# A change to a kernel

A Trainium2 kernel in Tile for eight cores. Each change is traced through the code before it is run; then its result is given, and at the end why.

## The inputs

From the reference program:

~~~python
kernel_name = 'mk_adj_preln_d1_adj_r2_0ad647'
_drawn_inputs = setup_float32
def setup_float32(seed: int=0):
    np.random.seed(seed)
    _w = jnp.asarray
    def _rec_inputs():
        import jax
        import jax.numpy as jnp
        _gk = jax.random.key(0)
        x = 7.22e-05 + 1 * jax.random.normal(jax.random.fold_in(_gk, 1), (64, 128, 1024), jnp.float32)
        _a = jax.random.bernoulli(jax.random.fold_in(_gk, 2), 0.0625, (128, 128))
        _a = jnp.logical_or(_a, jnp.swapaxes(_a, -1, -2))
        _a = jnp.logical_or(_a, jnp.eye(128, dtype=bool))
        _af = _a.astype(jnp.float32)
        _af = _af * jax.random.uniform(jax.random.fold_in(_gk, 3), (128, 128), jnp.float32, 0.05, 0.27663)
        adj = _af
        return (x, adj)
    x, adj = _rec_inputs()
    def _L0_gnn_setup():
        import jax, jax.numpy as jnp
        import numpy as np
        N, B, T = (1024, 16, 128)
        key = jax.random.key(0)
        k1, k2, k3, k4 = jax.random.split(key, 4)
        x = jax.random.normal(k1, (B, T, N), dtype=jnp.float32)
        weight = jax.random.normal(k2, (T, T), dtype=jnp.float32) * (1.0 / np.sqrt(T))
        bias = jax.random.normal(k3, (T,), dtype=jnp.float32) * 0.01
        u = jax.random.uniform(k4, (N * N, 2), dtype=jnp.float32, minval=1e-06, maxval=1.0 - 1e-06)
        gumbel = -jnp.log(-jnp.log(u))
        return {'x': x, 'weight': weight, 'bias': bias, 'gumbel': gumbel}
    _L0_gnn_all = _L0_gnn_setup()
    _L0_gnn_in = {k: v for k, v in _L0_gnn_all.items() if k in ('bias', 'gumbel')}
    del _L0_gnn_all
    return {'x': x, 'adj': adj, 'L0_gnn_bias': _L0_gnn_in['bias'], 'L0_gnn_gumbel': _L0_gnn_in['gumbel']}
def setup_float32(seed=0):
    import zlib
    import numpy as np
    out = dict(_drawn_inputs(seed))
    spreads = {}
    factors = {'L0_gnn_bias': 8.0, 'L0_gnn_gumbel': 12.466}
    for name, (base, spread) in spreads.items():
        noise = np.random.default_rng([zlib.crc32(name.encode()), seed]).standard_normal(out[name].shape)
        drawn = base * np.exp(spread * noise) if base else spread * noise
        out[name] = jnp.asarray(drawn.astype(out[name].dtype))
    for name, factor in factors.items():
        out[name] = (out[name] * factor).astype(out[name].dtype)
    return out
def setup_inputs():
    return {k: jnp.asarray(v).astype(jnp.bfloat16) for k, v in setup_float32(0).items()}
~~~

## The kernel

This version passes the check below.

~~~python
import numpy as np
import concourse.bass as bass
from concourse import mybir
from concourse.libnrt import get_dma_mask_from_physical, logical_to_physical_core_id, PhysicalAddress
GROUPS = [list(range(8))]
ACT = mybir.ActivationFunctionType
ALU = mybir.AluOpType
ET = mybir.EngineType
BF = mybir.dt.bfloat16
F32 = mybir.dt.float32
EPS = 1e-5
LN_SCALE = float(2.0 ** 40)
def input_shard_spec():
    return {}
def _core(arm, r):
    return PhysicalAddress.from_phys(logical_to_physical_core_id(arm.logical - arm.logical % 8 + r))
def _engines(mask):
    return bin(mask).count("1")
def _after(tc, inst, dep):
    tc.add_manual_dep(inst.ins, dep.ins.name,
                      mybir.DependencyInfo(mybir.DependencyClass.Sync, mybir.DependencyReason.DATA), reason="order")
def kernel(tc, ins, outs):
    nc = tc.nc
    x, adj, bias, gum = ins["x"], ins["adj"], ins["L0_gnn_bias"], ins["L0_gnn_gumbel"]
    out = outs[0]
    V, S, G, T = nc.vector, nc.scalar, nc.gpsimd, nc.tensor
    ptab = np.arange(128)
    consts = np.zeros((128, 128 + 16 + 8), np.float32)
    consts[:, :128] = np.eye(128)
    consts[ptab, 128 + ptab % 16] = 1.0
    consts[ptab, 144 + ptab // 16] = 1.0
    ctab = nc.inline_tensor(consts)
    pid_s = nc.sync.partition_id()
    gview = gum[:, :].rearrange("(h r e j) two -> h r e (j two)", h=2, r=8, e=64, j=1024)
    keep = tc.alloc_tile_pool(name="keep", bufs=1)
    ps = tc.alloc_tile_pool(name="ps", bufs=1, space=bass.MemoryType.PSUM)
    xb = keep.tile([128, 8, 1024], BF, name="xb")
    xw = keep.tile([128, 8, 1024], BF, name="xw")
    y = [[keep.tile([128, 512], BF, name=f"y{h}_{b}") for b in range(8)] for h in range(2)]
    wall0 = keep.tile([128, 2, 8, 256], BF, name="wall0")
    wall1 = keep.tile([128, 8, 512], BF, name="wall1")
    wps = [keep.tile([128, n, 64], BF, name=f"wp{k}") for k, n in enumerate((4, 4, 8))]
    hb = keep.tile([128, 8, 1024], BF, name="hb")
    wt = keep.tile([128, 128], BF, name="wt")
    wb = keep.tile([128, 8, 128], BF, name="wb")
    mm = keep.tile([128, 1024], BF, name="mm")
    c2 = keep.tile([128, 1024], BF, name="c2")
    w = keep.tile([128, 8, 128], BF, name="w")
    ones = keep.tile([128, 128], BF, name="ones")
    fill = keep.tile([128, 512], BF, name="fill")
    tiny = keep.tile([128, 1], F32, name="tiny")
    lg = keep.tile([128, 129], F32, name="lg")
    dgr = keep.tile([128, 128], F32, name="dgr")
    dgc = keep.tile([128, 1], F32, name="dgc")
    dcn = keep.tile([128, 1, 1], F32, name="dcn")
    dinv_all = keep.tile([128, 8, 1], F32, name="dinv_all")
    bias_f = keep.tile([128, 1], F32, name="bias_f")
    bank = lambda n=512: ps.tile([128, n], F32, tag="bank", bufs=7, name="bank")
    pair = lambda: [bank(), bank()]
    with tc.sbuf_pool(name="early", bufs=1) as early:
        bcol = early.tile([128, 1], BF, name="bcol")
        xt = early.tile([128, 8, 1024], BF, name="xt")
        ct = early.tile([128, 152], F32, name="ct")
        grow = early.tile([128, 1024, 2], BF, name="grow")
        gcol = early.tile([128, 8, 2, 64, 2], BF, name="gcol")
        xa = early.tile([128, 1024], BF, name="xa")
        sta = early.tile([128, 64, 2], F32, name="sta")
        xs = [early.tile([128, 8, 2, 128], BF, name=f"nma{k}") for k in range(4)]
        junk = ps.tile([128, 512], F32, tag="junk", bufs=1, name="junk")
        S.preload_act_table_set("natural_log_exp_and_others")
        gv2 = gum[:, :].rearrange("(h c e h2 r e2) two -> h e c h2 r (e2 two)", h=2, c=8, e=64, h2=2, r=8, e2=64)
        for arm in tc.SwitchCoreId([ET.SP], n=128):
            r = arm.logical % 8
            for bo in range(8):
                nc.sync.dma_start(out=xt[:, bo, :], in_=x[8 * bo:8 * bo + 8, 16 * r:16 * r + 16, :])
                if bo == 1:
                    nc.sync.dma_start(out=ct[:], in_=ctab[:, :])
            for h in range(2):
                nc.sync.dma_start(out=grow[64 * h:64 * h + 64, :, :],
                                  in_=gview[h, r, :, :].rearrange("e (j two) -> e j two", two=2))
            for h in range(2):
                for h2 in range(2):
                    nc.sync.dma_start(out=gcol[64 * h:64 * h + 64, :, h2, :, :].rearrange("p c e two -> p c (e two)"),
                                      in_=gv2[h, :, :, h2, r, :])
            nc.sync.dma_start(out=wt[:], in_=adj[:, :])
            nc.sync.dma_start(out=bcol[:], in_=bias.rearrange("(p a) -> p a", a=1))
        xbl = [nc.sync.dma_start(out=xb[:, 2 * q:2 * q + 2, :],
                                 in_=x[bass.ds(pid_s * 8 + 2 * q, 2), :, :].rearrange("b t n -> t b n"))
               for q in range(4)]
        ident = ct[:, 0:128]
        sel = ct[:, 128:144]
        msk = ct[:, 144:152]
        G.memset(ones[:], 1.0)
        G.memset(fill[:], 1.0)
        epsc = early.tile([128, 1], F32, name="epsc")
        G.memset(epsc[:], EPS)
        lnb = early.tile([128, 1], F32, name="lnb")
        G.memset(lnb[:], float(0.5 * np.log(LN_SCALE)))
        G.memset(tiny[:], 1e-18)
        sel64 = early.tile([128, 16], F32, name="sel64")
        negi = early.tile([128, 1, 128], F32, name="negi")
        with tc.collective(replica_groups=GROUPS, sems=22,
                           shared_outs=[xa[:], sta[:], *[t[:] for t in xs], dinv_all[:], wall0[:], wall1[:]]) as cc, \
                tc.manual_schedule(engines={ET.PE, ET.Activation, ET.DVE, ET.Pool}):
            def busy(n, rhs):
                for _ in range(n):
                    T.matmul(junk[:], lhsT=ones[:], rhs=rhs, start=True, stop=True)
            nmr = early.tile([128, 8, 2], F32, name="nmr")
            var = early.tile([128, 8], F32, name="var")
            lnv = early.tile([128, 8], F32, name="lnv")
            selr = early.tile([128, 8, 16], BF, name="selr")
            drow = early.tile([128, 1024], F32, name="drow")
            dcol = early.tile([128, 8, 128], F32, name="dcol")
            dmin = early.tile([128, 8, 128], F32, name="dmin")
            pav = pair()
            hs = {}
            def total(bo):
                scv = early.tile([128, 1024], BF, name="scv", bufs=2)
                V.tensor_scalar(out=scv[:], in0=xt[:, bo, :], scalar1=-1.0 / 1024, scalar2=0.0,
                                op0=ALU.mult, op1=ALU.add, accum_out=nmr[:, bo, 0:1])
                scr = early.tile([128, 1024], BF, name="scr", bufs=2)
                S.activation(scr[:], xt[:, bo, :], ACT.Square, bias=nmr[:, bo, 0:1], accum_out=var[:, bo:bo + 1])
            def relu(bo, E=V):
                hs[bo] = early.tile([128, 1024], BF, name="h0", bufs=8)
                E.tensor_scalar(out=hs[bo][:], in0=xt[:, bo, :], scalar1=nmr[:, bo, 0:1], scalar2=0.0,
                                op0=ALU.add, op1=ALU.max)
            def rstd(a, z):
                S.activation(lnv[:, a:z], var[:, a:z], ACT.Ln, scale=1.0 / 1024, bias=epsc[:])
                S.activation(nmr[:, a:z, 1], lnv[:, a:z], ACT.Exp, scale=-0.5)
            def average(bo, E):
                E.tensor_scalar(out=selr[:, bo, :], in0=sel64[:], scalar1=nmr[:, bo, 1:2], scalar2=None, op0=ALU.mult)
                for q in range(2):
                    T.matmul(pav[q][0:16, :], lhsT=selr[:, bo, :],
                             rhs=hs[bo][:].rearrange("p (h c e) -> p c h e", h=2, c=8)[:, 4 * q:4 * q + 4],
                             start=(bo == 0), stop=(bo == 7))
            busy(8, fill[:])
            pid_v = nc.vector.partition_id()
            total(0)
            total(1)
            relu(0)
            V.tensor_scalar(out=sel64[:], in0=sel, scalar1=1.0 / 64, scalar2=None, op0=ALU.mult)
            V.tensor_scalar(out=negi[:, 0, :], in0=ident, scalar1=-1e30, scalar2=None, op0=ALU.mult)
            total(2)
            relu(1)
            busy(2, hs[1][:, 0:512])
            total(3)
            rstd(0, 3)
            relu(2)
            busy(2, hs[2][:, 0:512])
            total(4)
            relu(3)
            busy(2, hs[3][:, 0:512])
            total(5)
            relu(4)
            busy(2, hs[4][:, 0:512])
            for bo in range(3):
                average(bo, G)
            rstd(3, 6)
            total(6)
            relu(5)
            st6 = early.tile([128, 2, 6], F32, name="st6")
            for q in range(2):
                V.bn_stats(out=st6[:, q, :], in_=xt[:, 7, 512 * q:512 * q + 512])
            ag = early.tile([128, 2], F32, name="ag")
            V.bn_aggr(out=ag[:], in_=st6[:].rearrange("p a b -> p (a b)"))
            relu(6)
            V.tensor_scalar(out=nmr[:, 7, 0:1], in0=ag[:, 0:1], scalar1=-1.0, scalar2=None, op0=ALU.mult)
            V.tensor_scalar(out=var[:, 7:8], in0=ag[:, 1:2], scalar1=1024.0, scalar2=None, op0=ALU.mult)
            for bo in range(3, 6):
                average(bo, V)
            relu(7)
            rstd(6, 8)
            average(6, V)
            average(7, V)
            gr = grow[:].rearrange("p (h c e) two -> p h c e two", h=2, c=8)
            dr = drow[:].rearrange("p (c h e) -> p h c e", c=8, h=2)
            for h in range(2):
                for q in range(2):
                    G.tensor_tensor(out=dr[:, h, 4 * q:4 * q + 4], in0=gr[:, h, 4 * q:4 * q + 4, :, 1],
                                    in1=gr[:, h, 4 * q:4 * q + 4, :, 0], op=ALU.subtract)
            gc = gcol[:].rearrange("p c h e two -> p c (h e) two")
            def thresholds(qs):
                for q in qs:
                    G.tensor_tensor(out=dcol[:, q], in0=gc[:, q, :, 1], in1=gc[:, q, :, 0], op=ALU.subtract)
            thresholds(range(5))
            V.tensor_tensor(out=drow[:].rearrange("p (c d) -> p c d", c=8)[:, bass.ds(pid_v, 1), :],
                            in0=drow[:].rearrange("p (c d) -> p c d", c=8)[:, bass.ds(pid_v, 1), :], in1=negi[:], op=ALU.add)
            dT = pair()
            for c in range(8):
                T.transpose(out=dT[c // 4][:, 128 * (c % 4):128 * (c % 4) + 128], in_=drow[:, 128 * c:128 * c + 128], identity=ident)
            pay = early.tile([16, 1024], BF, name="pay")
            S.copy(pay[:, 0:512], pav[0][0:16, :])
            evac = V.tensor_copy(out=pay[:, 512:1024], in_=pav[1][0:16, :])
            for q in (2, 3):
                _after(tc, xbl[q], evac)
            inc = cc.remote_dma_broadcast_einops(xa[:], pay[:], remote_sem=cc.sems[0], repeat="R p f -> S (R p) f")
            cc.wait_inc(cc.sems[0], inc, acquire=[xa[:]])
            thresholds(range(5, 8))
            dTv = [t[:].rearrange("p (c d) -> p c d", c=4) for t in dT]
            strhs = early.tile([128, 8, 8, 2], F32, name="strhs")
            for k in range(2):
                V.tensor_tensor(out=strhs[:, :, :, k], in0=nmr[:, :, k].unsqueeze(2).to_broadcast([128, 8, 8]),
                                in1=msk.unsqueeze(1).to_broadcast([128, 8, 8]), op=ALU.mult)
            pst = bank(128)
            T.matmul(pst[0:16, :], lhsT=sel, rhs=strhs[:].rearrange("p a b c -> p (a b c)"), start=True, stop=True)
            pays = early.tile([16, 64, 2], F32, name="pays")
            S.copy(pays[:].rearrange("p a b -> p (a b)"), pst[0:16, :])
            inc = cc.remote_dma_broadcast_einops(sta[:], pays[:], remote_sem=cc.sems[1], repeat="R p b k -> S (R p) b k")
            cc.wait_inc(cc.sems[1], inc, acquire=[sta[:]])
            def minimum(q):
                V.tensor_tensor(out=dmin[:, 4 * q:4 * q + 4], in0=dTv[q], in1=dcol[:, 4 * q:4 * q + 4], op=ALU.min)
            minimum(0)
            minimum(1)
            V.tensor_copy(out=bias_f[:], in_=bcol[:])
            busy(5, fill[:])
            xav = xa[:].rearrange("p (c d) -> p c d", c=8)
            xo = early.tile([128, 1, 128], BF, name="xo")
            V.tensor_copy(out=xo[:], in_=xav[:, bass.ds(pid_v, 1), :])
            xof = xo[:, 0, :]
            sqo = early.tile([128, 128], BF, name="sqo")
            V.tensor_tensor(out=sqo[:], in0=xof, in1=xof, op=ALU.mult)
            pn, pnc = bank(128), bank(8)
            T.matmul(pn[:], lhsT=ones[:], rhs=sqo[:], start=True, stop=True)
            rn = early.tile([128, 136], F32, name="rn")
            def rnorm(dst, src):
                V.tensor_scalar(out=dst, in0=src, scalar1=1e-24, scalar2=None, op0=ALU.max)
                S.activation(dst, dst, ACT.Ln, scale=LN_SCALE)
                S.activation(dst, dst, ACT.Exp, scale=-0.5, bias=lnb[:])
            rnorm(rn[:, 8:136], pn[:])
            sq = early.tile([128, 1024], BF, name="sq")
            V.tensor_tensor(out=sq[:], in0=xa[:], in1=xa[:], op=ALU.mult)
            busy(2, fill[:])
            for c in range(8):
                T.matmul(pnc[:, c:c + 1], lhsT=sq[:, 128 * c:128 * c + 128], rhs=ones[:, 0:1], start=True, stop=True)
            xd = early.tile([128, 128], BF, name="xd")
            V.tensor_tensor(out=xd[:], in0=xof, in1=rn[:, 8:136], op=ALU.mult)
            rnorm(rn[:, 0:8], pnc[:])
            pc = pair()
            pcc = lambda c: pc[c // 4][:, 128 * (c % 4):128 * (c % 4) + 128]
            nm = early.tile([128, 8, 128], BF, name="nm")
            am = early.tile([128, 8, 128], BF, name="am")
            for c in range(8):
                T.matmul(pcc(c), lhsT=xav[:, c, :], rhs=xd[:], start=True, stop=True)
            for c in range(8):
                V.scalar_tensor_tensor(out=nm[:, c, :], in0=pcc(c), scalar=rn[:, c:c + 1],
                                       in1=dmin[:, c, :], op0=ALU.mult, op1=ALU.is_gt)
                if c % 2 == 1:
                    k = c // 2
                    inc = cc.remote_dma_broadcast_einops(xs[k][:], nm[:, 2 * k:2 * k + 2, :],
                                                         remote_sem=cc.sems[2 + k], repeat="R p c f -> S p R c f")
                    cc.wait_inc(cc.sems[2 + k], inc, acquire=[xs[k][:]])
            busy(10, fill[:])
            sto = early.tile([128, 8, 2], F32, name="sto")
            hv = hb[:].rearrange("p b (c d) -> p b c d", c=8)
            amf = am[:].rearrange("p c d -> p (c d)")
            wf = w[:].rearrange("p c d -> p (c d)")
            V.tensor_copy(out=sto[:], in_=sta[:, bass.ds(pid_v * 8, 8), :])
            for b in range(8):
                lastw = G.tensor_scalar(out=wb[:, b, :], in0=wt[:], scalar1=sto[:, b, 1:2], scalar2=None, op0=ALU.mult)
            tc.hold_ready_signals(GROUPS, lastw.ins, stream="land")
            for c in range(8):
                V.scalar_tensor_tensor(out=am[:, c, :], in0=pcc(c), scalar=rn[:, c:c + 1],
                                       in1=dcol[:, c, :], op0=ALU.mult, op1=ALU.is_gt)
            for b in range(8):
                V.tensor_scalar(out=hb[:, b, :].rearrange("p (c h e) -> p h c e", c=8, h=2),
                                in0=xb[:, b, :].rearrange("p (h c e) -> p h c e", h=2, c=8),
                                scalar1=sto[:, b, 0:1], scalar2=0.0, op0=ALU.add, op1=ALU.max)
            pcm = pair()
            def hw(b):
                px = pair()
                for c in range(8):
                    T.matmul(px[c // 4][:, 128 * (c % 4):128 * (c % 4) + 128], lhsT=hv[:, b, c, :], rhs=wb[:, b, :], start=True, stop=True)
                return px
            def hw_out(b, px):
                for q in range(2):
                    S.copy(xw[:, 4 * q:4 * q + 4, 128 * b:128 * b + 128], px[q][:].rearrange("p (c o) -> p c o", c=4))
            def common(k):
                for r in range(8):
                    for c in range(2):
                        T.matmul(pcm[r // 4][:, 128 * (r % 4):128 * (r % 4) + 128], lhsT=xs[k][:, r, c, :], rhs=nm[:, 2 * k + c, :],
                                 start=(k == 0 and c == 0 and r % 4 == 0), stop=(k == 3 and c == 1 and r % 4 == 3))
            common(0)
            busy(1, fill[:])
            common(1)
            hw_out(0, hw(0))
            common(2)
            common(3)
            def gate(q):
                V.scalar_tensor_tensor(out=mm[:, 512 * q:512 * q + 512], in0=pcm[q][:], scalar=1.0,
                                       in1=amf[:, 512 * q:512 * q + 512], op0=ALU.is_gt, op1=ALU.mult)
            for q in range(2):
                gate(q)
                S.square(c2[:, 512 * q:512 * q + 512], pcm[q][:])
            pdg, pdc = bank(128), bank(1)
            px1 = hw(1)
            busy(2, fill[:])
            for q in range(2):
                sl = slice(512 * q, 512 * q + 512)
                V.tensor_tensor(out=wf[:, sl], in0=mm[:, sl], in1=c2[:, sl], op=ALU.mult)
            for cs in ((0, 1, 2, 3), (4, 5, 6, 7)):
                for c in cs:
                    T.matmul(pdc[:], lhsT=w[:, c, :], rhs=ones[:, 0:1], start=(c == 0), stop=(c == 7))
                for c in cs:
                    T.matmul(pdg[:], lhsT=ones[:], rhs=w[:, c, :], start=(c == 0), stop=(c == 7))
            S.activation(lg[:, 128:129], pdc[:], ACT.Ln, bias=tiny[:])
            S.activation(lg[:, 0:128], pdg[:], ACT.Ln, bias=tiny[:])
            S.activation(dgc[:], lg[:, 128:129], ACT.Exp, scale=-0.5)
            S.activation(dgr[:], lg[:, 0:128], ACT.Exp, scale=-0.5)
            V.scalar_tensor_tensor(out=dcn[:, 0, :], in0=pdc[:], scalar=0.0, in1=dgc[:], op0=ALU.is_gt, op1=ALU.mult)
            inc = cc.remote_dma_broadcast_einops(dinv_all[:], dcn[:], remote_sem=cc.sems[18], repeat="R p a f -> S p (R a) f")
            cc.wait_inc(cc.sems[18], inc, acquire=[dinv_all[:]])
            def wnorm(k, c0, c1, e0):
                V.tensor_tensor(out=wps[k][:], in0=w[:, c0:c1, e0:e0 + 64],
                                in1=dgr[:, e0:e0 + 64].unsqueeze(1).to_broadcast([128, c1 - c0, 64]), op=ALU.mult)
            for k in range(2):
                wnorm(k, 4 * k, 4 * k + 4, 0)
                inc = cc.remote_dma_broadcast_einops(wall0[:, k], wps[k][:].rearrange("p c e -> p (c e)"),
                                                     remote_sem=cc.sems[19 + k], repeat="R p f -> S p R f")
                cc.wait_inc(cc.sems[19 + k], inc, acquire=[wall0[:, k]])
            wnorm(2, 0, 8, 64)
            inc = cc.remote_dma_broadcast_einops(wall1[:], wps[2][:].rearrange("p c e -> p (c e)"),
                                                 remote_sem=cc.sems[21], repeat="R p f -> S p R f")
            cc.wait_inc(cc.sems[21], inc, acquire=[wall1[:]])
            hw_out(1, px1)
            for b in range(2, 8):
                hw_out(b, hw(b))
            busy(2, fill[:])
    with tc.sbuf_pool(name="landp", bufs=1) as lp:
        land = [[lp.tile([128, 7, 512], BF, name=f"land{h}_{b}") for b in range(8)] for h in range(2)]
        pieces = [(0, 0, 0, 256), (0, 0, 256, 512)] + [(h, b, 0, 512) for h in range(2) for b in range(8) if (h, b) != (0, 0)]
        with tc.collective(replica_groups=GROUPS, sems=17, stream="land",
                           shared_outs=[l[:] for row in land for l in row]) as cc:
            w0 = wall0[:].rearrange("p k d (c e) -> p k c d e", c=4)
            w1 = wall1[:].rearrange("p d (c e) -> p c d e", c=8)
            po = {}
            def product(h, b):
                po[b % 4] = bank()
                for c in range(8):
                    T.matmul(po[b % 4][:], lhsT=xw[:, c, 128 * b:128 * b + 128],
                             rhs=w1[:, c] if h else w0[:, c // 4, c % 4], start=(c == 0), stop=(c == 7))
            def result(h, b, a, z):
                V.scalar_tensor_tensor(out=y[h][b][:, a:z], in0=po[b % 4][:, a:z], scalar=bias_f[:],
                                       in1=xb[:, b, 512 * h + a:512 * h + z], op0=ALU.add, op1=ALU.add)
            def scale(b):
                for c in range(8):
                    V.tensor_scalar(out=xw[:, c, 128 * b:128 * b + 128], in0=xw[:, c, 128 * b:128 * b + 128],
                                    scalar1=dinv_all[:, c, :], scalar2=None, op0=ALU.mult)
            def gather(ps):
                for arm in tc.SwitchCoreId([ET.Pool], n=128):
                    rank = arm.logical % 8
                    to = _core(arm, 0)
                    if rank != 0:
                        mask = get_dma_mask_from_physical(arm.pa.phys, to.phys)
                        for i in ps:
                            h, b, a, z = pieces[i]
                            cc.remote_dma(land[h][b][:, rank - 1, a:z], y[h][b][:, a:z], remote_sem=cc.sems[i],
                                          pid=to.pnc, routing_id=to.rid, dma_engine_mask=mask)
                    else:
                        cc.wait_entry_barrier(synchronizes=[])
                        n = sum(_engines(get_dma_mask_from_physical(_core(arm, r).phys, arm.pa.phys)) for r in range(1, 8))
                        for i in ps:
                            h, b, a, z = pieces[i]
                            cc.wait_inc(cc.sems[i], n, acquire=[land[h][b][:, :, a:z]])
            with tc.manual_schedule(engines={ET.PE, ET.Activation, ET.DVE}):
                scale(0)
                scale(1)
                for c in range(8):
                    S.mul(xw[:, c, 512:1024], xw[:, c, 512:1024], dinv_all[:, c, :])
                for b in range(4):
                    product(0, b)
                    if b == 0:
                        scale(2)
                        result(0, 0, 0, 256)
                        result(0, 0, 256, 512)
                        scale(3)
                    else:
                        result(0, b, 0, 512)
                for h in range(2):
                    for b in range(8):
                        if h or b > 3:
                            product(h, b)
                            result(h, b, 0, 512)
            gather(range(17))
        ov = out.rearrange("(r b) o n -> b o r n", b=8)
        for arm in tc.SwitchCoreId([ET.SP], n=128):
            if arm.logical % 8 == 0:
                def own(i):
                    h, b, a, z = pieces[i]
                    nc.sync.dma_start(out=out[b, :, 512 * h + a:512 * h + z], in_=y[h][b][:, a:z])
                def rest(i):
                    h, b, a, z = pieces[i]
                    nc.sync.dma_start(out=ov[b, :, 1:8, 512 * h + a:512 * h + z], in_=land[h][b][:, :, a:z])
                own(0)
                own(1)
                for i in range(len(pieces)):
                    rest(i)
                    if i and i + 1 < len(pieces):
                        own(i + 1)
    ps.release()
    keep.release()
~~~

## The check

Each version is built for the chip and then run in the instruction-level simulator with its race detector on. The run must end, and the outputs must be finite and agree with the reference within bounds. A version can fail by a data race, a semaphore race, a deadlock, NaN or inf, wrong values, a read of memory that it has not written, or a refusal by the build. The simulator fills memory that was never written with NaN and refuses most reads of bytes that still belong to an earlier tile. Tile gives a tile its slot at its first write; tiles of one tag take their slots in the order in which the code first writes them, while other ready work may be reordered; a deadlock over slots is found when the kernel is built.

## Change 1, to the kernel above

~~~diff
--- before.py
+++ after.py
@@ -32,11 +32,25 @@
     ctab = nc.inline_tensor(consts)
     pid_s = nc.sync.partition_id()
     gview = gum[:, :].rearrange("(h r e j) two -> h r e (j two)", h=2, r=8, e=64, j=1024)
+    def gather(cc, pieces):
+        for arm in tc.SwitchCoreId([ET.Pool], n=128):
+            rank = arm.logical % 8
+            to = _core(arm, 0)
+            if rank != 0:
+                mask = get_dma_mask_from_physical(arm.pa.phys, to.phys)
+                for src, dst, sem in pieces:
+                    cc.remote_dma(dst[:, rank - 1, :], src, remote_sem=sem,
+                                  pid=to.pnc, routing_id=to.rid, dma_engine_mask=mask)
+            else:
+                cc.wait_entry_barrier(synchronizes=[])
+                n = sum(_engines(get_dma_mask_from_physical(_core(arm, r).phys, arm.pa.phys)) for r in range(1, 8))
+                for src, dst, sem in pieces:
+                    cc.wait_inc(sem, n, acquire=[dst])
     keep = tc.alloc_tile_pool(name="keep", bufs=1)
     ps = tc.alloc_tile_pool(name="ps", bufs=1, space=bass.MemoryType.PSUM)
     xb = keep.tile([128, 8, 1024], BF, name="xb")
     xw = keep.tile([128, 8, 1024], BF, name="xw")
-    y = [[keep.tile([128, 512], BF, name=f"y{h}_{b}") for b in range(8)] for h in range(2)]
+    y = [[None if h == b == 0 else keep.tile([128, 512], BF, name=f"y{h}_{b}") for b in range(8)] for h in range(2)]
     wall0 = keep.tile([128, 2, 8, 256], BF, name="wall0")
     wall1 = keep.tile([128, 8, 512], BF, name="wall1")
     wps = [keep.tile([128, n, 64], BF, name=f"wp{k}") for k, n in enumerate((4, 4, 8))]
@@ -55,6 +69,8 @@
     dcn = keep.tile([128, 1, 1], F32, name="dcn")
     dinv_all = keep.tile([128, 8, 1], F32, name="dinv_all")
     bias_f = keep.tile([128, 1], F32, name="bias_f")
+    land00 = keep.tile([128, 7, 512], BF, name="land0_0")
+    y00 = [keep.tile([128, 256], BF, name=f"y0_0{k}") for k in range(2)]
     bank = lambda n=512: ps.tile([128, n], F32, tag="bank", bufs=7, name="bank")
     pair = lambda: [bank(), bank()]
     with tc.sbuf_pool(name="early", bufs=1) as early:
@@ -99,8 +115,8 @@
         G.memset(tiny[:], 1e-18)
         sel64 = early.tile([128, 16], F32, name="sel64")
         negi = early.tile([128, 1, 128], F32, name="negi")
-        with tc.collective(replica_groups=GROUPS, sems=22,
-                           shared_outs=[xa[:], sta[:], *[t[:] for t in xs], dinv_all[:], wall0[:], wall1[:]]) as cc, \
+        with tc.collective(replica_groups=GROUPS, sems=24,
+                           shared_outs=[xa[:], sta[:], *[t[:] for t in xs], dinv_all[:], wall0[:], wall1[:], land00[:]]) as cc, \
                 tc.manual_schedule(engines={ET.PE, ET.Activation, ET.DVE, ET.Pool}):
             def busy(n, rhs):
                 for _ in range(n):
@@ -142,17 +158,17 @@
             V.tensor_scalar(out=negi[:, 0, :], in0=ident, scalar1=-1e30, scalar2=None, op0=ALU.mult)
             total(2)
             relu(1)
-            busy(2, hs[1][:, 0:512])
+            busy(3, hs[1][:, 0:512])
             total(3)
             rstd(0, 3)
             relu(2)
-            busy(2, hs[2][:, 0:512])
+            busy(3, hs[2][:, 0:512])
             total(4)
             relu(3)
-            busy(2, hs[3][:, 0:512])
+            busy(3, hs[3][:, 0:512])
             total(5)
             relu(4)
-            busy(2, hs[4][:, 0:512])
+            busy(3, hs[4][:, 0:512])
             for bo in range(3):
                 average(bo, G)
             rstd(3, 6)
@@ -318,83 +334,69 @@
                                                      remote_sem=cc.sems[19 + k], repeat="R p f -> S p R f")
                 cc.wait_inc(cc.sems[19 + k], inc, acquire=[wall0[:, k]])
             wnorm(2, 0, 8, 64)
-            inc = cc.remote_dma_broadcast_einops(wall1[:], wps[2][:].rearrange("p c e -> p (c e)"),
-                                                 remote_sem=cc.sems[21], repeat="R p f -> S p R f")
-            cc.wait_inc(cc.sems[21], inc, acquire=[wall1[:]])
-            hw_out(1, px1)
-            for b in range(2, 8):
-                hw_out(b, hw(b))
-            busy(2, fill[:])
-    with tc.sbuf_pool(name="landp", bufs=1) as lp:
-        land = [[lp.tile([128, 7, 512], BF, name=f"land{h}_{b}") for b in range(8)] for h in range(2)]
-        pieces = [(0, 0, 0, 256), (0, 0, 256, 512)] + [(h, b, 0, 512) for h in range(2) for b in range(8) if (h, b) != (0, 0)]
-        with tc.collective(replica_groups=GROUPS, sems=17, stream="land",
-                           shared_outs=[l[:] for row in land for l in row]) as cc:
             w0 = wall0[:].rearrange("p k d (c e) -> p k c d e", c=4)
             w1 = wall1[:].rearrange("p d (c e) -> p c d e", c=8)
-            po = {}
-            def product(h, b):
-                po[b % 4] = bank()
-                for c in range(8):
-                    T.matmul(po[b % 4][:], lhsT=xw[:, c, 128 * b:128 * b + 128],
-                             rhs=w1[:, c] if h else w0[:, c // 4, c % 4], start=(c == 0), stop=(c == 7))
-            def result(h, b, a, z):
-                V.scalar_tensor_tensor(out=y[h][b][:, a:z], in0=po[b % 4][:, a:z], scalar=bias_f[:],
-                                       in1=xb[:, b, 512 * h + a:512 * h + z], op0=ALU.add, op1=ALU.add)
             def scale(b):
                 for c in range(8):
                     V.tensor_scalar(out=xw[:, c, 128 * b:128 * b + 128], in0=xw[:, c, 128 * b:128 * b + 128],
                                     scalar1=dinv_all[:, c, :], scalar2=None, op0=ALU.mult)
-            def gather(ps):
-                for arm in tc.SwitchCoreId([ET.Pool], n=128):
-                    rank = arm.logical % 8
-                    to = _core(arm, 0)
-                    if rank != 0:
-                        mask = get_dma_mask_from_physical(arm.pa.phys, to.phys)
-                        for i in ps:
-                            h, b, a, z = pieces[i]
-                            cc.remote_dma(land[h][b][:, rank - 1, a:z], y[h][b][:, a:z], remote_sem=cc.sems[i],
-                                          pid=to.pnc, routing_id=to.rid, dma_engine_mask=mask)
-                    else:
-                        cc.wait_entry_barrier(synchronizes=[])
-                        n = sum(_engines(get_dma_mask_from_physical(_core(arm, r).phys, arm.pa.phys)) for r in range(1, 8))
-                        for i in ps:
-                            h, b, a, z = pieces[i]
-                            cc.wait_inc(cc.sems[i], n, acquire=[land[h][b][:, :, a:z]])
+            def first(p0, cs):
+                for c in cs:
+                    for q in p0:
+                        T.matmul(po0[q][:], lhsT=xw[:, c, 0:128], rhs=w0[:, c // 4, c % 4, 4 * q:4 * q + 4],
+                                 start=(c == 0), stop=(c == 7))
+            hw_out(1, px1)
+            scale(0)
+            scale(1)
+            for b in (2, 3):
+                hw_out(b, hw(b))
+            po0 = [bank(256), bank(256)]
+            first((0, 1), range(4))
+            hw_out(4, hw(4))
+            first((0,), range(4, 8))
+            first((1,), range(4, 8))
+            for q in range(2):
+                V.scalar_tensor_tensor(out=y00[q][:], in0=po0[q][:], scalar=bias_f[:], in1=xb[:, 0, 256 * q:256 * q + 256],
+                                       op0=ALU.add, op1=ALU.add)
+            scale(2)
+            gather(cc, [(y00[q][:], land00[:, :, 256 * q:256 * q + 256], cc.sems[22 + q]) for q in range(2)])
+            inc = cc.remote_dma_broadcast_einops(wall1[:], wps[2][:].rearrange("p c e -> p (c e)"),
+                                                 remote_sem=cc.sems[21], repeat="R p f -> S p R f")
+            cc.wait_inc(cc.sems[21], inc, acquire=[wall1[:]])
+            for b in range(5, 8):
+                hw_out(b, hw(b))
+    with tc.sbuf_pool(name="landp", bufs=1) as lp:
+        pieces = [(h, b) for h in range(2) for b in range(8)][1:]
+        land = {p: lp.tile([128, 7, 512], BF, name="land%d_%d" % p) for p in pieces}
+        with tc.collective(replica_groups=GROUPS, sems=15, stream="land", shared_outs=[t[:] for t in land.values()]) as cc:
+            def product(h, b):
+                po = bank()
+                for c in range(8):
+                    T.matmul(po[:], lhsT=xw[:, c, 128 * b:128 * b + 128],
+                             rhs=w1[:, c] if h else w0[:, c // 4, c % 4], start=(c == 0), stop=(c == 7))
+                V.scalar_tensor_tensor(out=y[h][b][:], in0=po[:], scalar=bias_f[:],
+                                       in1=xb[:, b, 512 * h:512 * h + 512], op0=ALU.add, op1=ALU.add)
             with tc.manual_schedule(engines={ET.PE, ET.Activation, ET.DVE}):
-                scale(0)
-                scale(1)
                 for c in range(8):
                     S.mul(xw[:, c, 512:1024], xw[:, c, 512:1024], dinv_all[:, c, :])
-                for b in range(4):
-                    product(0, b)
-                    if b == 0:
-                        scale(2)
-                        result(0, 0, 0, 256)
-                        result(0, 0, 256, 512)
+                for h, b in pieces:
+                    product(h, b)
+                    if (h, b) == (0, 1):
                         scale(3)
-                    else:
-                        result(0, b, 0, 512)
-                for h in range(2):
-                    for b in range(8):
-                        if h or b > 3:
-                            product(h, b)
-                            result(h, b, 0, 512)
-            gather(range(17))
+            gather(cc, [(y[h][b][:], land[h, b][:], cc.sems[i]) for i, (h, b) in enumerate(pieces)])
         ov = out.rearrange("(r b) o n -> b o r n", b=8)
         for arm in tc.SwitchCoreId([ET.SP], n=128):
             if arm.logical % 8 == 0:
-                def own(i):
-                    h, b, a, z = pieces[i]
-                    nc.sync.dma_start(out=out[b, :, 512 * h + a:512 * h + z], in_=y[h][b][:, a:z])
-                def rest(i):
-                    h, b, a, z = pieces[i]
-                    nc.sync.dma_start(out=ov[b, :, 1:8, 512 * h + a:512 * h + z], in_=land[h][b][:, :, a:z])
-                own(0)
-                own(1)
-                for i in range(len(pieces)):
-                    rest(i)
-                    if i and i + 1 < len(pieces):
-                        own(i + 1)
+                for q in range(2):
+                    nc.sync.dma_start(out=out[0, :, 256 * q:256 * q + 256], in_=y00[q][:])
+                for q in range(2):
+                    nc.sync.dma_start(out=ov[0, :, 1:8, 256 * q:256 * q + 256], in_=land00[:, :, 256 * q:256 * q + 256])
+                    h, b = pieces[q]
+                    nc.sync.dma_start(out=out[b, :, 512 * h:512 * h + 512], in_=y[h][b][:])
+                for i, (h, b) in enumerate(pieces):
+                    nc.sync.dma_start(out=ov[b, :, 1:8, 512 * h:512 * h + 512], in_=land[h, b][:])
+                    if i + 2 < len(pieces):
+                        h, b = pieces[i + 2]
+                        nc.sync.dma_start(out=out[b, :, 512 * h:512 * h + 512], in_=y[h][b][:])
     ps.release()
     keep.release()
~~~

### Trace

1. The diff, hunk by hunk.
 (a) `gather(cc, pieces)` becomes a helper taking (src, dst, sem) triples.
 (b) `y[0][0]` becomes None. `land00` (7168 B) and two `y00` tiles (512 B each) join `keep`.
 (c) The first collective takes `sems=24` and gains `land00[:]` in `shared_outs`.
 (d) Four `busy(2, hs[..])` become `busy(3, ..)`.
 (e) The block-0 product, `scale(0)` to `scale(2)` and the gather of `y00` move into the first collective, ahead of the wall1 broadcast. `po0` takes two `bank` slots.
 (f) The second collective has `sems=15`, 15 pieces and a dict `land`.
 (g) The SP stores are rewritten.

2. Names and indices. Is `y[0][0]` still read? `pieces` is `[(h, b) ...][1:]`, so (0,0) is absent from `product`, the second `gather` and the stores of `y[h][b]`. `land` is keyed by the same tuples. `w0` and `w1` are views made before the data arrives, and views read nothing. `w1` is first read at piece (1,0), after `cc.wait_inc(cc.sems[21], inc, acquire=[wall1[:]])`.

3. Semaphores. The first collective uses 0, 1, 2..5, 18, 19, 20, 21, 22 and 23, so the highest index is 23 of 24. The second uses 0..14 of 15. The sum is 39, as before (22 + 17). Sems 22 and 23 each carry one piece only, so no foreign increment can fill a wait. Rank 0 waits for n, the engine count summed over seven senders, and each sender issues one `remote_dma` per sem. These counts match.

4. SBUF, in bytes.
 keep before: xb, xw, y and hb 4×16384 = 65536; walls 16384; wps 2048; wt 256; wb 2048; mm, c2 and w 6144; ones 256; fill 1024; tiny 32; lg 544; dgr 512; four small tiles 128. Total 94912. After: y loses 1024, y00 adds 1024, land00 adds 7168, giving 102080.
 landp: 15×7168 = 107520, so the sum is 209600. Before it was 94912 + 16×7168 = 209600, the same figure, under about 208 KiB.
 early comes to about 92.7 kB, so that phase peaks near 194.8 kB. Space holds.

5. PSUM slots. First-write order near the tail, on the PE in program order: pcm0, pcm1, hw0 a/b, px1 a/b, pdc, pdg, hw2 a/b, hw3 a/b, po0[0], po0[1], hw4 a/b. (`pdg, pdc = bank(128), bank(1)` precedes `px1 = hw(1)` in text, but their first writes follow it.) With 7 slots, po0[0], po0[1], hw4 a and hw4 b have all got their slots only once px1 b, pdc, pdg and hw2 a are released. Their readers are `hw_out(1, px1)`, the `dcn` operation on DVE, the `lg` activation and `hw_out(2)`. All stand earlier on their engines than anything depending on the new tenants. While po0 stays open across `hw(4)`, four slots are held. `hw(5)` to `hw(7)` then reuse slots from among those of hw2 b, hw3, po0 and hw4, whose readers are all queued before. No slot cycle appears.

6. Accumulation. Can hw(4), issued between the two halves of `first`, clear po0's bits? The Trainium skill says a starting matmul clears bits over its whole bank × quadrants. po0[0], po0[1] and hw4's pair are separate tiles, each padded to one bank, so c=4..7 still add to c=0..3. `start` falls at c=0 and `stop` at c=7 in both groups.

7. Shapes. `w0[:, c // 4, c % 4, 4 * q:4 * q + 4]` is [128,4,64], 256 columns into po0[q] [128,256]. Column d·64+e of the old 512 maps to half q = d//4, and the residual reads `xb[:, 0, 256*q:...]`. The stores place it at `256 * q`. Values agree with the old halves.

8. Data before use. `first` reads xw block 0, written by `hw_out(0)` and then scaled by `scale(0)`. `dinv_all` is acquired on sems[18], and wall0 halves k=0 and k=1 on 19 and 20, all earlier in the text. `scale(1)` follows `hw_out(1)`, and `scale(2)` follows `hw_out(2)`. Block 3 is scaled after piece (0,1) and before (0,3)'s matmuls. Blocks 4 to 7 are scaled by `S.mul` after `hw_out(7)`. Each block is scaled exactly once.

9. Does DVE stall the broadcasts? `wnorm(0..2)` precede `scale(0)` on DVE, so the wall sends never wait for a scaled block. ACT has `hw_out(1)`, 2, 3, 4 in the same order as the PE.

10. Pool order. Rank 0 blocks in `cc.wait_inc(sem, n, acquire=[dst])` before its wall1 broadcast. Could that cycle across cores? A peer's y00 needs dinv_all and wall0 from all cores, which rank 0 sent earlier, and no wall1. A peer sends y00 before waiting on wall1. Rank 0 therefore proceeds, and peers receive wall1 afterwards. No cycle.

11. `cc.wait_entry_barrier(synchronizes=[])` now runs on rank 0 in a collective where rank 0 has already broadcast. In the old code it ran in the second collective, and rank 0 sent nothing in that collective. Whether a second barrier wait is satisfied at once, or is refused, the printed lines do not show. The same holds for `SwitchCoreId` on Pool inside a manual schedule that includes Pool. No printed line makes either fail.

12. land00 lives in `keep` and aliases no early tile; nothing else writes it before the sends. Ranks write disjoint `rank - 1` rows. The SP reads of land00 come after the rank-0 acquire of both 256-column slices. y00 is never overwritten. The other land tiles still overlay early's space, and no read of an early tile was added after `lastw`; `hold_ready_signals` for "land" is unchanged.

13. The stores: y00 twice, land00 twice, pieces[0] and [1] inside that loop, then 15 rests with `pieces[i + 2]` for i=0..12. All 16 blocks are covered on both sides. The extra `busy` matmuls write only junk from a written hs.

14. Weighing: no fault follows from the printed lines. The riskiest new access is rank 0's SP read of land00, closed by `cc.wait_inc(sem, n, acquire=[dst])`. The residue is the repeated entry barrier and the switch under the manual schedule. The forecast is a pass.

Verdict before the run: it passes the check (chance of passing: 71 in 100).

### Result

The version passed the check.

## Why change 1 passed

A near version read memory that it had not written, or went out of bounds:

~~~text
concourse.bass_interp.WorkerFailure: Worker process crashed during simulation: 1 (exit code 1), 2 (exit code 1), 4 (exit code 1), 5 (exit code 1), 6 (exit code 1)
Worker 1 raised RuntimeError: Attempt to read data for sbuf tensor xw_104 (id: 7) accessed memory that's uninitialized
(The other workers' errors are in this exception's `raised`, and on stderr.)
~~~

From that version to this one:

~~~diff
--- before.py
+++ after.py
@@ -346,7 +346,7 @@
                         T.matmul(po0[q][:], lhsT=xw[:, c, 0:128], rhs=w0[:, c // 4, c % 4, 4 * q:4 * q + 4],
                                  start=(c == 0), stop=(c == 7))
+            hw_out(1, px1)
             scale(0)
             scale(1)
-            hw_out(1, px1)
             for b in (2, 3):
                 hw_out(b, hw(b))
~~~

The change moves `scale(1)` out of the second collective and into the first, close to the write it depends on. `hw_out(1, px1)` is the only write of xw block 1 (columns 128 to 255 of each c) before the scale. `scale(1)` reads and rewrites the same columns in place. This version has `hw_out(1, px1)` before `scale(0)` and `scale(1)`, so the DVE read follows the ACT copy. `scale(0)` is covered by the earlier `hw_out(0, hw(0))`, and `scale(2)` by `hw_out(2, hw(2))`.

The near version differs only in having `hw_out(1, px1)` after the two scales. Tile draws dependencies from the order of the code, so a read placed before its writer gets no edge from it. The message names `xw_104` as uninitialized but no instruction; the only read of `xw` that stands before its writer in that version is `scale(1)`. Even without that refusal, the later copy would have overwritten the scaled block and left block 1 without its `dinv_all` factor (not run).

In the kernel before the change, every `hw_out` stood in the first collective and every scale in the second.

The early gather holds because `acquire=[dst]` covers both slices of `land00`: rank 0's later SP reads of them wait for the count. The chip itself was not run.

The trace in hindsight. Step 8 decided it: "`scale(1)` follows `hw_out(1)`" is the exact order that the near version breaks. Step 14 named the `land00` read as the riskiest access instead; that read is closed by the line it quoted.

Step 10 is false in "Rank 0 blocks in `cc.wait_inc(sem, n, acquire=[dst])`" and in "peers receive wall1 afterwards". By default the call executes nothing and holds no engine; later accesses to the acquired buffers wait. Rank 0's wall1 broadcast is not held behind the y00 counts, so there is no cycle to break.

Step 9 is false in "the wall sends never wait for a scaled block". It holds for the two wall0 sends. The wall1 broadcast now stands behind the `y00` sends of ranks 1 to 7 in the Pool's order, and `y00` needs `scale(0)`. That delays wall1 but closes no cycle, since `y00` needs no wall1.

Step 11 left two points open. The result settles that `wait_entry_barrier` after rank 0's broadcasts and the Pool switch inside the manual schedule build and run. The counts in steps 3, 4, 5 and 13 recompute as stated.

To carry over. When an in-place update is moved earlier, past or next to the copies that fill its buffer, check block by block that the filling write stands before it in the code, since Tile takes dependencies from that order.
